# A change to a kernel

A Trainium2 kernel in raw Bass for eight cores. Each change is traced through the code before it is run; then its result is given, and at the end why.

## The kernel

This version passes the check below.

~~~python
from contextlib import ExitStack
import concourse.bass as bass
from concourse import mybir
P = 128
F32 = mybir.dt.float32
F32R = mybir.dt.float32r
I32 = mybir.dt.int32
U32 = mybir.dt.uint32
ALU = mybir.AluOpType
ACT = mybir.ActivationFunctionType
CORES = 8
N_FEAT = 32
DEPTH = 256
HALVES = DEPTH // P
N_DENSE = 16
TILES = 2
ROWS = TILES * P
LOOKED = (1, 6, 18, 23, 24)
N_LOOK = len(LOOKED)
GATHERED = tuple(f for f in range(N_FEAT) if f not in LOOKED)
F = len(GATHERED)
SLOTS = GATHERED + LOOKED
ROW_TILES = 8
CHUNKS = 2 * N_LOOK
CHUNK_TILES = ROW_TILES // 2
GATHERS = ROWS * F // P
UNITS = GATHERS // 2
UNIT = 2 * P
LAST_UNIT = UNITS - 1
assert UNITS * UNIT == ROWS * F
X_RING = 28
PACE = 200
STAGE_RING = 3
PART_RING = 5
ONEHOT_RING = 4
IDS_FIRST = 2
QUAD = P // N_FEAT
Q = P // QUAD
QUADS = TILES * Q
GROUP = 4
GROUPS = QUADS // GROUP
TILE_GROUPS = Q // GROUP
K_TILES = 4
B = 8
BLOCKS = ((8, 0), (16, 0), (24, 0), (24, 16))
SQUARES = (8, 24)
EARLY_BLOCKS, LATE_BLOCKS = (1, 2), (0, 3)
T_COLUMNS = (slice(16, 24), slice(24, 32), slice(0, 16))
T_PIECES = len(T_COLUMNS)
WARM_FIRST, WARM_LAST = 28, 8
LOOK_AT = {n: (2 * n, 2 * n + 1) for n in range(N_LOOK)}
DOTS_FROM = N_LOOK - 1
QUADS_A_STEP = 5
def quads_until(step):
    if step < DOTS_FROM:
        return 0
    whole = UNIT * min(step, UNITS) // F // QUAD
    return whole if step >= UNITS else min(whole, QUADS_A_STEP * (step - DOTS_FROM + 1))
def groups_until(step):
    return quads_until(step) // GROUP
FIRST_DONE = next(step for step in range(UNITS) if quads_until(step) >= Q)
STAGES = (None, None, "turn", "layer1a", "layer1b", "layer2", "layer3")
FIRST_TILE_AT = {FIRST_DONE + k: what for k, what in enumerate(STAGES)}
LAYER1_PARTS = {"layer1a": (0, 1), "layer1b": (2, 3)}
def by_dve(u):
    if u <= DOTS_FROM:
        return u in (DOTS_FROM - 2, DOTS_FROM)
    if FIRST_DONE < u <= FIRST_DONE + 2:
        return False
    return u % 2 == 0 and u != LAST_UNIT
def copied_by_dve(u):
    return sum(by_dve(v) or v == LAST_UNIT for v in range(u))
def copied_by_act(u):
    return sum(not by_dve(v) for v in range(u))
def unit_spans(u):
    spans, at = [], 0
    while at < UNIT:
        row, slot = divmod(UNIT * u + at, F)
        left = UNIT - at
        if slot or left < F:
            piece = (at, row, 1, slot, min(F - slot, left))
        else:
            piece = (at, row, left // F, 0, F)
        spans.append(piece)
        at += piece[2] * piece[4]
    return spans
def row_places():
    return [(q // Q, Q * j + q % Q) for q in range(QUADS) for j in range(QUAD)]
def operand_rows():
    def row(a, b):
        i, m = sorted((SLOTS[a], SLOTS[b]))
        return i * (2 * N_FEAT - i - 1) // 2 + (m - i - 1)
    n_pairs = N_FEAT * (N_FEAT - 1) // 2
    rows = []
    for m0, i0 in BLOCKS:
        for m in range(m0, m0 + B):
            for i in range(i0, i0 + 2 * B):
                if m == i:
                    rows.append(n_pairs + B * SQUARES.index(m0) + m - m0)
                elif m0 <= i < m:
                    rows.append(row(i - B, m - B))
                else:
                    rows.append(row(i, m))
    assert sorted(rows) == list(range(n_pairs + N_DENSE))
    return rows
def build(nc, ids, ids_looked, joined, tables, dense, w1, b1, w2, b2, w3, y):
    H1, H2 = w1.shape[2], w2.shape[2]
    M1, M2 = H1 // P, H2 // P
    TABLE_P = tables[0].shape[0]
    TABLE_SPLIT = TABLE_P // 16 * 16
    with ExitStack() as ctx:
        def sb(name, shape, dt=F32):
            return ctx.enter_context(nc.sbuf_tensor(name, shape, dt))
        def ps(name, shape):
            return ctx.enter_context(nc.psum_tensor(name, shape, F32))
        def sem(name):
            return ctx.enter_context(nc.semaphore(name))
        ids_sb = sb("ids_sb", [P, 2, GATHERS], I32)
        rows_sb = sb("rows_sb", [P, GATHERS], U32)
        X = sb("X", [P, X_RING, DEPTH])
        pace = sb("pace", [P, PACE])
        XT = sb("XT", [P, HALVES, ROWS, N_FEAT])
        ids_all = sb("ids_all", [P, N_LOOK, ROWS], I32)
        row_of = sb("row_of", [P, ROW_TILES])
        stage = [sb(f"stage{k}", [P, ROW_TILES, DEPTH]) for k in range(STAGE_RING)]
        def chunk_of(q):
            n, c = divmod(q, 2)
            return stage[n % STAGE_RING][0:TABLE_P, CHUNK_TILES * c:CHUNK_TILES * (c + 1), :]
        part_hi = [sb(f"part_hi{k}", [P, CHUNK_TILES, DEPTH], F32R) for k in range(PART_RING)]
        part_lo = [sb(f"part_lo{k}", [P, CHUNK_TILES, DEPTH], F32R) for k in range(PART_RING)]
        onehot = [sb(f"onehot{k}", [P, CHUNK_TILES, ROWS], F32R) for k in range(ONEHOT_RING)]
        Z = sb("Z", [P, N_FEAT, Q])
        T = sb("T", [P, 2, N_FEAT, N_FEAT // 2])
        TT = sb("TT", [P, K_TILES, P])
        h1 = sb("h1", [P, M1, P])
        h2 = sb("h2", [P, M2, P])
        y_sb = sb("y_sb", [1, TILES, P])
        dense_sb = sb("dense_sb", [P, TILES, N_DENSE])
        w1_sb = sb("w1_sb", [P, K_TILES, H1])
        w2_sb = sb("w2_sb", [P, M1, H2])
        w3_sb = sb("w3_sb", [P, M2])
        b1_sb = sb("b1_sb", [P, M1])
        b2_sb = sb("b2_sb", [P, M2])
        ident = sb("ident", [P, P])
        below = sb("below", [P, B, B])
        xt_ps = [ps(f"xt_ps{k}", [P, HALVES, UNIT]) for k in range(2)]
        dots_ps = [ps(f"dots_ps{k}", [P, GROUP, P]) for k in range(2)]
        def turned_rows(u, h):
            return xt_ps[h][:, 0, :] if u == LAST_UNIT else xt_ps[u % 2][:, h, :]
        banks = [ps(f"bank{k}", [P, 4, P]) for k in range(4)]
        look_ps = [[banks[2 * k + h][:, 0:2, :].rearrange("p a b -> p (a b)") for h in range(HALVES)] for k in range(2)]
        turn_banks = [banks[0:3], [xt_ps[0][:, :, :].rearrange("p h (k b) -> p (h k) b", b=P),
                                   dots_ps[0],
                                   xt_ps[1][:, :, :].rearrange("p h (k b) -> p (h k) b", b=P)]]
        TURNED_AT = {EARLY_BLOCKS[0]: (0, 0), EARLY_BLOCKS[1]: (1, 0), LATE_BLOCKS[0]: (2, 0), LATE_BLOCKS[1]: (2, 1)}
        H2_BANK = (0, 1)
        Y_BANK = 2
        WARM_BANK = 3
        ids_landed = sem("ids_landed")
        ids_all_landed = sem("ids_all_landed")
        ids_rest_landed = sem("ids_rest_landed")
        table_landed = [sem(f"table_landed{n}") for n in range(N_LOOK)]
        dense_landed = sem("dense_landed")
        w1_landed = sem("w1_landed")
        w2_landed = sem("w2_landed")
        small_landed = sem("small_landed")
        gathered = [sem(f"gathered{g}") for g in range(GATHERS)]
        paced = sem("paced")
        rows_ready = sem("rows_ready")
        row_of_ready = sem("row_of_ready")
        hi_ready = sem("hi_ready")
        lo_ready = sem("lo_ready")
        onehot_ready = sem("onehot_ready")
        looked_up = sem("looked_up")
        looked_stored = sem("looked_stored")
        ident_zeroed = sem("ident_zeroed")
        ident_ready = sem("ident_ready")
        below_ready = sem("below_ready")
        turned = sem("turned")
        xt_by_dve = sem("xt_by_dve")
        xt_by_act = sem("xt_by_act")
        dots_done = sem("dots_done")
        z_by_dve = sem("z_by_dve")
        z_by_act = sem("z_by_act")
        z_turned = sem("z_turned")
        squares_set = sem("squares_set")
        t_ready = sem("t_ready")
        c_turned = sem("c_turned")
        tt_by_dve = sem("tt_by_dve")
        tt_by_act = sem("tt_by_act")
        h1_summed = sem("h1_summed")
        h1_by_act = sem("h1_by_act")
        h1_by_dve = sem("h1_by_dve")
        h2_summed = sem("h2_summed")
        h2_by_act = sem("h2_by_act")
        h2_by_dve = sem("h2_by_dve")
        y_summed = sem("y_summed")
        y_ready = sem("y_ready")
        y_stored = sem("y_stored")
        block = ctx.enter_context(nc.Block())
        @block.sync
        def _(sp):
            def load_table(n):
                if n >= STAGE_RING:
                    sp.wait_ge(lo_ready, 2 * (n - STAGE_RING + 1))
                for rows in (slice(0, TABLE_SPLIT), slice(TABLE_SPLIT, TABLE_P)):
                    sp.dma_start(stage[n % STAGE_RING][rows, :, :], tables[n][rows, :, :]).then_inc(table_landed[n], 16)
            sp.dma_start(ids_sb[:, :, :], ids).then_inc(ids_landed, 16)
            def load_ids(n, end):
                sp.dma_start(ids_all[:, n:end, :],
                             ids_looked[:, n:end, :].broadcast_to([P, end - n, ROWS])).then_inc(ids_rest_landed if n else ids_all_landed, 16)
            load_ids(0, IDS_FIRST)
            load_table(0)
            load_ids(IDS_FIRST, N_LOOK)
            for n in range(1, N_LOOK):
                load_table(n)
            sp.dma_start(dense_sb[:, :, :], dense).then_inc(dense_landed, 16)
            sp.dma_start(w1_sb[:, :, :], w1).then_inc(w1_landed, 16)
            sp.dma_start(w2_sb[:, :, :], w2).then_inc(w2_landed, 16)
            sp.dma_start(b1_sb[:, :], b1).then_inc(small_landed, 16)
            sp.dma_start(b2_sb[:, :], b2).then_inc(small_landed, 16)
            sp.dma_start(w3_sb[:, :], w3).then_inc(small_landed, 16)
            sp.wait_ge(y_ready, TILES)
            sp.dma_start(y, y_sb[:, :, :].rearrange("o t b -> o (t b)")).then_inc(y_stored, 16)
            sp.wait_ge(y_stored, 16)
        @block.gpsimd
        def _(pool):
            pool.iota(row_of[:, :], pattern=[[1, ROW_TILES]], base=0, channel_multiplier=ROW_TILES,
                      allow_small_or_imprecise_dtypes=True).then_inc(row_of_ready, 1)
            pool.memset(ident[:, :], 0.0).then_inc(ident_zeroed, 1)
            pool.wait_ge(ident_zeroed, 1)
            pool.affine_select(out=ident[:, :], in_=ident[:, :], compare_op=ALU.not_equal, fill=1.0,
                               base=0, pattern=[[-1, P]], channel_multiplier=1).then_inc(ident_ready, 1)
            pool.memset(below[:, :, :], 1.0).then_inc(below_ready, 1)
            pool.wait_ge(below_ready, 1)
            pool.affine_select(out=below[:, :, :], in_=below[:, :, :], compare_op=ALU.is_gt, fill=0.0, base=0,
                               pattern=[[1, B], [-1, B]], channel_multiplier=0).then_inc(below_ready, 1)
            pool.wait_ge(rows_ready, 1)
            for g in range(GATHERS):
                if g > 0:
                    if g >= X_RING and g % 2 == 0:
                        pool.wait_ge(turned, (g - X_RING) // 2 + 1)
                    pool.memset(pace[:, :], 0.0).then_inc(paced, 1)
                    pool.wait_ge(paced, g)
                pool.indirect_dma_start(
                    X[:, g % X_RING, :], None, joined, bass.IndirectOffsetOnAxis(rows_sb[:, g:g + 1], 0)
                ).then_inc(gathered[g], 16)
        @block.tensor
        def _(pe):
            def wait_copied(u):
                if copied_by_dve(u):
                    pe.wait_ge(xt_by_dve, copied_by_dve(u))
                if copied_by_act(u):
                    pe.wait_ge(xt_by_act, copied_by_act(u))
            def turn_unit(u):
                if u >= 2:
                    wait_copied(u if u == LAST_UNIT else u - 1)
                for e in range(2):
                    g = 2 * u + e
                    pe.wait_ge(gathered[g], 16)
                    for h in range(HALVES):
                        last = pe.transpose(turned_rows(u, h)[:, e * P:(e + 1) * P], X[:, g % X_RING, h * P:(h + 1) * P],
                                            ident[:, :])
                last.then_inc(turned, 1)
            def keep_warm(turns):
                for _ in range(turns):
                    pe.transpose(banks[WARM_BANK][:, 0, :], ident[:, :], ident[:, :])
            def look_up(q):
                n, c = divmod(q, 2)
                pe.wait_ge(onehot_ready, q + 1)
                for part, ready in ((part_hi, hi_ready), (part_lo, lo_ready)):
                    pe.wait_ge(ready, q + 1)
                    for h in range(HALVES):
                        if c == 0 and n > 1 and part is part_hi:
                            pe.wait_ge(looked_stored, HALVES * (n - 2) + h + 1)
                        for r in range(CHUNK_TILES):
                            last = pe.matmul(look_ps[n % 2][h], part[q % PART_RING][0:TABLE_P, r, h * P:(h + 1) * P],
                                             onehot[q % ONEHOT_RING][0:TABLE_P, r, :],
                                             start=c == 0 and part is part_hi and r == 0,
                                             stop=c == 1 and part is part_lo and r == CHUNK_TILES - 1)
                        if part is part_lo:
                            last.then_inc(looked_up, 1)
            def dots(first, end):
                for q in range(first, end):
                    g, place = divmod(q, GROUP)
                    if q == 0:
                        pe.wait_ge(looked_stored, HALVES * N_LOOK)
                    if g >= 2 and place == 0:
                        pe.wait_ge(z_by_dve, g - 1)
                        pe.wait_ge(z_by_act, g - 1)
                    for h in range(HALVES):
                        rows = XT[:, h, QUAD * q:QUAD * (q + 1), :].rearrange("p b f -> p (b f)")
                        last = pe.matmul(dots_ps[g % 2][:, place, :], rows, rows,
                                         start=(h == 0), stop=(h == HALVES - 1))
                    if place == GROUP - 1:
                        last.then_inc(dots_done, 1)
            def turn_c(t, blocks):
                if t > 0:
                    pe.wait_ge(y_ready, t)
                for k in blocks:
                    bank, place = TURNED_AT[k]
                    m0, i0 = BLOCKS[k]
                    if k in EARLY_BLOCKS:
                        pe.wait_ge(z_turned, T_PIECES * t + EARLY_BLOCKS.index(k) + 1)
                    else:
                        pe.wait_ge(t_ready, t + 1)
                    pe.transpose(turn_banks[t][bank][:, place, :], T[:, i0 // (2 * B), m0:m0 + B, :].rearrange("p m i -> p (m i)"),
                                 ident[:, :]).then_inc(c_turned, 1)
            def layer1(t, m, blocks):
                for k in blocks:
                    if k in EARLY_BLOCKS:
                        pe.wait_ge(tt_by_act, len(EARLY_BLOCKS) * t + EARLY_BLOCKS.index(k) + 1)
                    else:
                        pe.wait_ge(tt_by_dve, t + 1)
                    last = pe.matmul(banks[m][:, m, :], w1_sb[:, k, m * P:(m + 1) * P], TT[:, k, :],
                                     start=(k == EARLY_BLOCKS[0]), stop=(k == LATE_BLOCKS[-1]))
                if LATE_BLOCKS[-1] in blocks:
                    last.then_inc(h1_summed, 1)
            def layer2(t):
                for k in range(M1):
                    if k == 0:
                        pe.wait_ge(h1_by_dve, M1 // 2 * t + 1)
                    pe.wait_ge((h1_by_act, h1_by_dve)[k % 2], M1 // 2 * t + k // 2 + 1)
                    for m in range(M2):
                        last = pe.matmul(banks[H2_BANK[m]][:, m, :], w2_sb[:, k, m * P:(m + 1) * P], h1[:, k, :],
                                         start=(k == 0), stop=(k == M1 - 1))
                        if k == M1 - 1:
                            last.then_inc(h2_summed, 1)
            def layer3(t):
                for k in range(M2):
                    pe.wait_ge((h2_by_act, h2_by_dve)[k], t + 1)
                    last = pe.matmul(banks[Y_BANK][0:1, 3, :], w3_sb[:, k:k + 1], h2[:, k, :],
                                     start=(k == 0), stop=(k == M2 - 1))
                last.then_inc(y_summed, 1)
            pe.wait_ge(ident_ready, 1)
            keep_warm(WARM_FIRST)
            for step in range(UNITS):
                for q in LOOK_AT.get(step, ()):
                    look_up(q)
                turn_unit(step)
                if quads_until(step) > quads_until(step - 1):
                    wait_copied(step)
                    dots(quads_until(step - 1), quads_until(step))
                what = FIRST_TILE_AT.get(step)
                if what == "turn":
                    turn_c(0, EARLY_BLOCKS + LATE_BLOCKS)
                if what == "layer1a":
                    pe.wait_ge(w1_landed, 16)
                    pe.wait_ge(w2_landed, 16)
                    pe.wait_ge(small_landed, 48)
                for m in LAYER1_PARTS.get(what, ()):
                    layer1(0, m, EARLY_BLOCKS + LATE_BLOCKS)
                if what == "layer2":
                    layer2(0)
                if what == "layer3":
                    layer3(0)
            wait_copied(UNITS)
            dots(quads_until(UNITS - 1), QUADS)
            keep_warm(WARM_LAST)
            turn_c(TILES - 1, EARLY_BLOCKS)
            for k in EARLY_BLOCKS:
                for m in range(M1):
                    layer1(TILES - 1, m, (k,))
                    if k == EARLY_BLOCKS[1] and m == 0:
                        turn_c(TILES - 1, LATE_BLOCKS)
            for m in range(M1):
                layer1(TILES - 1, m, LATE_BLOCKS)
            layer2(TILES - 1)
            layer3(TILES - 1)
        def copy_turned(engine_copy, u):
            for at, row, rows, slot, slots in unit_spans(u):
                done = engine_copy(XT[:, :, row:row + rows, slot:slot + slots],
                                   xt_ps[u % 2][:, :, at:at + rows * slots].rearrange("p h (b f) -> p h b f", f=slots))
            return done
        def copy_last_turned(engine_copy, h):
            for at, row, rows, slot, slots in unit_spans(LAST_UNIT):
                done = engine_copy(XT[:, h, row:row + rows, slot:slot + slots],
                                   turned_rows(LAST_UNIT, h)[:, at:at + rows * slots].rearrange("p (b f) -> p b f", f=slots))
            return done
        def copy_dots(engine_copy, g, samples):
            first = GROUP * g % Q
            for j in samples:
                own = slice(N_FEAT * j, N_FEAT * (j + 1))
                done = engine_copy(Z[own, :, first:first + GROUP].rearrange("p m q -> p q m"), dots_ps[g % 2][own, :, own])
            return done
        @block.vector
        def _(dve):
            def make_lo(q):
                dve.wait_ge(hi_ready, q + 1)
                dve.tensor_tensor(part_lo[q % PART_RING][0:TABLE_P], chunk_of(q),
                                  part_hi[q % PART_RING][0:TABLE_P].bitcast(F32), ALU.subtract).then_inc(lo_ready, 1)
            def make_onehot(q):
                n, c = divmod(q, 2)
                if n == IDS_FIRST and c == 0:
                    dve.wait_ge(ids_rest_landed, 16)
                if q >= ONEHOT_RING:
                    dve.wait_ge(looked_up, HALVES * (q - ONEHOT_RING + 1))
                rows = row_of[0:TABLE_P, CHUNK_TILES * c:CHUNK_TILES * (c + 1)].rearrange("p (r o) -> p r o", o=1)
                each = ids_all[0:TABLE_P, n:n + 1, :]
                shape = [TABLE_P, CHUNK_TILES, ROWS]
                dve.tensor_tensor(onehot[q % ONEHOT_RING][0:TABLE_P, :, :], each.broadcast_to(shape), rows.broadcast_to(shape),
                                  ALU.is_equal).then_inc(onehot_ready, 1)
            def group_dots(g):
                dve.wait_ge(dots_done, g + 1)
                copy_dots(dve.tensor_copy, g, range(0, QUAD // 2)).then_inc(z_by_dve, 1)
            def turn_z(t):
                dve.wait_ge(z_by_dve, TILE_GROUPS * (t + 1))
                dve.wait_ge(z_by_act, TILE_GROUPS * (t + 1))
                if t > 0:
                    dve.wait_ge(c_turned, K_TILES * t)
                for columns in T_COLUMNS:
                    dve.transpose(T[:, :, columns, :].rearrange("p c m i -> p m c i"), Z[:, columns, :]).then_inc(z_turned, 1)
                if t == 0:
                    dve.wait_ge(below_ready, 2)
                    dve.wait_ge(dense_landed, 16)
                dve.wait_ge(z_turned, T_PIECES * (t + 1))
                def square(m):
                    return T[:, m // (2 * B), m:m + B, m % (2 * B):m % (2 * B) + B]
                for m in SQUARES:
                    done = dve.copy_predicated(square(m), below[:, :, :].bitcast(U32), square(m - B))
                done.then_inc(squares_set, 1)
                dve.wait_ge(squares_set, t + 1)
                for s, m in enumerate(SQUARES):
                    half = T[:, m // (2 * B), :, :].rearrange("p m i -> p (m i)")
                    at = m * 2 * B + m % (2 * B)
                    diagonal = half[:, at:at + (B - 1) * (2 * B + 1) + 1:2 * B + 1]
                    done = dve.tensor_copy(diagonal, dense_sb[:, t, B * s:B * s + B])
                done.then_inc(t_ready, 1)
            def operand(t):
                dve.wait_ge(c_turned, K_TILES * (t + 1))
                dve.tensor_copy(TT[:, 0:K_TILES:3, :], turn_banks[t][2][:, 0:2, :]).then_inc(tt_by_dve, 1)
            def relu1(t, m):
                dve.wait_ge(h1_summed, M1 * t + m + 1)
                dve.tensor_scalar(h1[:, m, :], banks[m][:, m, :], b1_sb[:, m:m + 1], 0.0,
                                  ALU.add, ALU.max).then_inc(h1_by_dve, 1)
            def relu2(t):
                m = 1
                dve.wait_ge(h2_summed, M2 * t + m + 1)
                dve.tensor_scalar(h2[:, m, :], banks[H2_BANK[m]][:, m, :], b2_sb[:, m:m + 1], 0.0,
                                  ALU.add, ALU.max).then_inc(h2_by_dve, 1)
            dve.wait_ge(ids_landed, 16)
            dve.tensor_tensor(rows_sb[:, :], ids_sb[:, 0, :], ids_sb[:, 1, :], ALU.add).then_inc(rows_ready, 1)
            dve.wait_ge(row_of_ready, 1)
            dve.wait_ge(ids_all_landed, 16)
            make_onehot(0)
            make_onehot(1)
            make_lo(0)
            make_lo(1)
            for q in range(2, ONEHOT_RING):
                make_onehot(q)
                make_lo(q)
            for step in range(UNITS):
                if by_dve(step):
                    dve.wait_ge(turned, step + 1)
                    copy_turned(dve.tensor_copy, step).then_inc(xt_by_dve, 1)
                if step == LAST_UNIT:
                    dve.wait_ge(turned, step + 1)
                    copy_last_turned(dve.tensor_copy, 0).then_inc(xt_by_dve, 1)
                for q in LOOK_AT.get(step, ()):
                    if q + ONEHOT_RING < CHUNKS:
                        make_onehot(q + ONEHOT_RING)
                        make_lo(q + ONEHOT_RING)
                for g in range(groups_until(step - 1), groups_until(step)):
                    group_dots(g)
                    if g == TILE_GROUPS - 1:
                        turn_z(0)
                what = FIRST_TILE_AT.get(step)
                if what == "turn":
                    operand(0)
                if what == "layer1a":
                    dve.wait_ge(small_landed, 48)
                for m in LAYER1_PARTS.get(what, ()):
                    if m % 2 == 1:
                        relu1(0, m)
                if what == "layer2":
                    relu2(0)
            for g in range(groups_until(UNITS - 1), GROUPS):
                group_dots(g)
            turn_z(TILES - 1)
            operand(TILES - 1)
            for m in range(1, M1, 2):
                relu1(TILES - 1, m)
            relu2(TILES - 1)
        @block.scalar
        def _(act):
            def copy(dst, src):
                return act.activation(dst, src, ACT.Copy)
            def make_hi(q):
                act.wait_ge(table_landed[q // 2], 32)
                if q >= PART_RING:
                    act.wait_ge(looked_up, HALVES * (q - PART_RING + 1))
                copy(part_hi[q % PART_RING][0:TABLE_P], chunk_of(q)).then_inc(hi_ready, 1)
            def store_looked(n):
                for h in range(HALVES):
                    act.wait_ge(looked_up, HALVES * (2 * n + 1) + h + 1)
                    copy(XT[:, h, :, F + n], look_ps[n % 2][h]).then_inc(looked_stored, 1)
            def group_dots(g):
                act.wait_ge(dots_done, g + 1)
                if g == TILE_GROUPS:
                    act.wait_ge(z_turned, T_PIECES)
                copy_dots(copy, g, range(QUAD // 2, QUAD)).then_inc(z_by_act, 1)
            def operand(t):
                for e, k in enumerate(EARLY_BLOCKS):
                    act.wait_ge(c_turned, K_TILES * t + e + 1)
                    copy(TT[:, k, :], turn_banks[t][e][:, 0, :]).then_inc(tt_by_act, 1)
            def relu1(t, m):
                act.wait_ge(h1_summed, M1 * t + m + 1)
                act.activation(h1[:, m, :], banks[m][:, m, :], ACT.Relu,
                               bias=b1_sb[:, m:m + 1]).then_inc(h1_by_act, 1)
            def relu2(t):
                m = 0
                act.wait_ge(h2_summed, M2 * t + m + 1)
                act.activation(h2[:, m, :], banks[H2_BANK[m]][:, m, :], ACT.Relu,
                               bias=b2_sb[:, m:m + 1]).then_inc(h2_by_act, 1)
            def out(t):
                act.wait_ge(y_summed, t + 1)
                copy(y_sb[:, t, :], banks[Y_BANK][0:1, 3, :]).then_inc(y_ready, 1)
            for q in range(ONEHOT_RING):
                make_hi(q)
            for step in range(UNITS):
                for q in LOOK_AT.get(step, ()):
                    if q % 2 == 1:
                        store_looked(q // 2)
                if step == LAST_UNIT:
                    act.wait_ge(turned, step + 1)
                    copy_last_turned(copy, 1).then_inc(xt_by_act, 1)
                elif not by_dve(step):
                    act.wait_ge(turned, step + 1)
                    copy_turned(copy, step).then_inc(xt_by_act, 1)
                for q in LOOK_AT.get(step, ()):
                    if q + ONEHOT_RING < CHUNKS:
                        make_hi(q + ONEHOT_RING)
                for g in range(groups_until(step - 1), groups_until(step)):
                    group_dots(g)
                what = FIRST_TILE_AT.get(step)
                if what == "turn":
                    operand(0)
                if what == "layer1a":
                    act.wait_ge(small_landed, 48)
                for m in LAYER1_PARTS.get(what, ()):
                    if m % 2 == 0:
                        relu1(0, m)
                if what == "layer2":
                    relu2(0)
                if what == "layer3":
                    out(0)
            for g in range(groups_until(UNITS - 1), GROUPS):
                group_dots(g)
            operand(TILES - 1)
            for m in range(0, M1, 2):
                relu1(TILES - 1, m)
            relu2(TILES - 1)
            out(TILES - 1)
def kernel(**inputs):
    import numpy as np
    import concourse.bacc as bacc
    from concourse.bass_utils import run_bass_kernel_spmd
    nc = bacc.Bacc("TRN2", target_bir_lowering=False, num_devices=1)
    per_core = [{} for _ in range(CORES)]
    def given(name, parts):
        parts = [np.ascontiguousarray(a) for a in parts]
        for arrays, a in zip(per_core, parts):
            arrays[name] = a
        return nc.dram_tensor(name, parts[0].shape, mybir.dt.from_np(parts[0].dtype), kind="ExternalInput").ap()
    def same(name, a):
        return given(name, [np.ascontiguousarray(a)] * CORES)
    joined = [np.asarray(inputs[f"tbl_{f}"]) for f in GATHERED]
    before = np.cumsum([0] + [t.shape[0] for t in joined[:-1]]).astype(np.int32)
    def pairs(a):
        return a.reshape(GATHERS, P).T
    ids_in = np.asarray(inputs["ids"])
    assert ids_in.shape[0] == CORES * ROWS
    ids = ids_in[:, list(GATHERED)].reshape(CORES, ROWS, F)
    before = pairs(np.broadcast_to(before, (ROWS, F)))
    ids = given("ids", [np.stack([pairs(ids[c]), before], axis=1) for c in range(CORES)])
    ids_looked = given("ids_looked", list(ids_in[:, list(LOOKED)].reshape(CORES, ROWS, N_LOOK).transpose(0, 2, 1)[:, None]))
    joined = same("joined", np.concatenate(joined, axis=0))
    tables = [np.asarray(inputs[f"tbl_{f}"]) for f in LOOKED]
    tables = [same(f"tbl_{f}", t.reshape(-1, ROW_TILES, DEPTH)) for f, t in zip(LOOKED, tables)]
    tile, lane = np.array(row_places()).T
    dense_in = np.asarray(inputs["dense_ctx"]).reshape(CORES, ROWS, N_DENSE)
    dense = np.empty((CORES, P, TILES, N_DENSE), dense_in.dtype)
    dense[:, lane, tile] = dense_in
    dense = given("dense_ctx", list(dense))
    def by_partition(w):
        return w.reshape(-1, P, w.shape[1]).transpose(1, 0, 2)
    w1 = same("w1", by_partition(np.asarray(inputs["W_top1"])[operand_rows()]))
    b1 = same("b1", np.asarray(inputs["b_top1"]).reshape(-1, P).T)
    w2 = same("w2", by_partition(np.asarray(inputs["W_top2"])))
    b2 = same("b2", np.asarray(inputs["b_top2"]).reshape(-1, P).T)
    w3 = same("w3", np.asarray(inputs["W_top3"]).reshape(-1, P).T)
    y = nc.dram_tensor("y", (1, ROWS), F32, kind="ExternalOutput").ap()
    build(nc, ids, ids_looked, joined, tables, dense, w1, b1, w2, b2, w3, y)
    result = run_bass_kernel_spmd(nc, per_core, core_ids=list(range(CORES)))
    y = np.stack([r["y"][0] for r in result.results])
    return y[:, tile * P + lane].reshape(-1, 1)
~~~

## The check

Each version is built for the chip and then run in the instruction-level simulator with its race detector on. The run must end, and the outputs must be finite and agree with the reference within bounds. A version can fail by a data race, a semaphore race, a deadlock, NaN or inf, wrong values, a read of memory that it has not written, or a refusal by the build. The simulator fills memory that was never written with NaN and refuses most reads of bytes that still belong to an earlier tile.

## Change 1, to the kernel above

~~~diff
--- before.py
+++ after.py
@@ -13,8 +13,7 @@
 DEPTH = 256
 HALVES = DEPTH // P
 N_DENSE = 16
-TILES = 2
-ROWS = TILES * P
+ROWS = 2 * P
 LOOKED = (1, 6, 18, 23, 24)
 N_LOOK = len(LOOKED)
 GATHERED = tuple(f for f in range(N_FEAT) if f not in LOOKED)
@@ -29,17 +28,27 @@
 LAST_UNIT = UNITS - 1
 assert UNITS * UNIT == ROWS * F
 X_RING = 28
-PACE = 200
+PACE = 320
 STAGE_RING = 3
 PART_RING = 5
 ONEHOT_RING = 4
 IDS_FIRST = 2
 QUAD = P // N_FEAT
 Q = P // QUAD
-QUADS = TILES * Q
+QUADS = ROWS // QUAD
+TILE_QUADS = (Q, Q // 2, Q // 2)
+TILES = len(TILE_QUADS)
+TILE_END = tuple(sum(TILE_QUADS[:t + 1]) for t in range(TILES))
 GROUP = 4
 GROUPS = QUADS // GROUP
-TILE_GROUPS = Q // GROUP
+GROUPS_END = tuple(end // GROUP for end in TILE_END)
+assert TILE_END[-1] == QUADS
+def tile_of(q):
+    return next(t for t in range(TILES) if q < TILE_END[t])
+def first_of(t):
+    return TILE_END[t] - TILE_QUADS[t]
+def columns_of(t):
+    return QUAD * TILE_QUADS[t]
 K_TILES = 4
 B = 8
 BLOCKS = ((8, 0), (16, 0), (24, 0), (24, 16))
@@ -58,15 +67,17 @@
     return whole if step >= UNITS else min(whole, QUADS_A_STEP * (step - DOTS_FROM + 1))
 def groups_until(step):
     return quads_until(step) // GROUP
-FIRST_DONE = next(step for step in range(UNITS) if quads_until(step) >= Q)
-STAGES = (None, None, "turn", "layer1a", "layer1b", "layer2", "layer3")
-FIRST_TILE_AT = {FIRST_DONE + k: what for k, what in enumerate(STAGES)}
+DONE_AT = tuple(next(step for step in range(UNITS) if quads_until(step) >= TILE_END[t]) for t in range(TILES - 1))
+STAGES = ((None, None, "turn", "layer1a", "layer1b", "layer2", "layer3"),
+          (None, "turn", "layer1a", "layer1b", "layer2", "layer3"))
+TILE_AT = {DONE_AT[t] + k: (t, what) for t in range(TILES - 1) for k, what in enumerate(STAGES[t])}
+assert len(TILE_AT) == sum(len(stages) for stages in STAGES) and max(TILE_AT) < UNITS
 LAYER1_PARTS = {"layer1a": (0, 1), "layer1b": (2, 3)}
 def by_dve(u):
     if u <= DOTS_FROM:
         return u in (DOTS_FROM - 2, DOTS_FROM)
-    if FIRST_DONE < u <= FIRST_DONE + 2:
-        return False
+    if any(done < u <= done + 2 for done in DONE_AT):
+        return u == LAST_UNIT - 1
     return u % 2 == 0 and u != LAST_UNIT
 def copied_by_dve(u):
     return sum(by_dve(v) or v == LAST_UNIT for v in range(u))
@@ -85,7 +96,9 @@
         at += piece[2] * piece[4]
     return spans
 def row_places():
-    return [(q // Q, Q * j + q % Q) for q in range(QUADS) for j in range(QUAD)]
+    return [(tile_of(q), Q * j + q - first_of(tile_of(q))) for q in range(QUADS) for j in range(QUAD)]
+def y_index():
+    return [QUAD * first_of(t) + lane // Q * TILE_QUADS[t] + lane % Q for t, lane in row_places()]
 def operand_rows():
     def row(a, b):
         i, m = sorted((SLOTS[a], SLOTS[b]))
@@ -129,12 +142,14 @@
         part_hi = [sb(f"part_hi{k}", [P, CHUNK_TILES, DEPTH], F32R) for k in range(PART_RING)]
         part_lo = [sb(f"part_lo{k}", [P, CHUNK_TILES, DEPTH], F32R) for k in range(PART_RING)]
         onehot = [sb(f"onehot{k}", [P, CHUNK_TILES, ROWS], F32R) for k in range(ONEHOT_RING)]
-        Z = sb("Z", [P, N_FEAT, Q])
+        Z_first = sb("Z_first", [P, N_FEAT, Q])
+        Z_late = stage[STAGE_RING - 1][:, 0:N_FEAT * Q // DEPTH, :].rearrange("p r (m q) -> p (r m) q", q=Q)
+        Z = (Z_first, Z_first, Z_late)
         T = sb("T", [P, 2, N_FEAT, N_FEAT // 2])
         TT = sb("TT", [P, K_TILES, P])
         h1 = sb("h1", [P, M1, P])
         h2 = sb("h2", [P, M2, P])
-        y_sb = sb("y_sb", [1, TILES, P])
+        y_sb = sb("y_sb", [1, ROWS])
         dense_sb = sb("dense_sb", [P, TILES, N_DENSE])
         w1_sb = sb("w1_sb", [P, K_TILES, H1])
         w2_sb = sb("w2_sb", [P, M1, H2])
@@ -149,7 +164,7 @@
             return xt_ps[h][:, 0, :] if u == LAST_UNIT else xt_ps[u % 2][:, h, :]
         banks = [ps(f"bank{k}", [P, 4, P]) for k in range(4)]
         look_ps = [[banks[2 * k + h][:, 0:2, :].rearrange("p a b -> p (a b)") for h in range(HALVES)] for k in range(2)]
-        turn_banks = [banks[0:3], [xt_ps[0][:, :, :].rearrange("p h (k b) -> p (h k) b", b=P),
+        turn_banks = [banks[0:3], banks[0:3], [xt_ps[0][:, :, :].rearrange("p h (k b) -> p (h k) b", b=P),
                                    dots_ps[0],
                                    xt_ps[1][:, :, :].rearrange("p h (k b) -> p (h k) b", b=P)]]
         TURNED_AT = {EARLY_BLOCKS[0]: (0, 0), EARLY_BLOCKS[1]: (1, 0), LATE_BLOCKS[0]: (2, 0), LATE_BLOCKS[1]: (2, 1)}
@@ -221,7 +236,7 @@
             sp.dma_start(b2_sb[:, :], b2).then_inc(small_landed, 16)
             sp.dma_start(w3_sb[:, :], w3).then_inc(small_landed, 16)
             sp.wait_ge(y_ready, TILES)
-            sp.dma_start(y, y_sb[:, :, :].rearrange("o t b -> o (t b)")).then_inc(y_stored, 16)
+            sp.dma_start(y, y_sb[:, :]).then_inc(y_stored, 16)
             sp.wait_ge(y_stored, 16)
         @block.gpsimd
         def _(pool):
@@ -312,7 +327,7 @@
                         pe.wait_ge(tt_by_act, len(EARLY_BLOCKS) * t + EARLY_BLOCKS.index(k) + 1)
                     else:
                         pe.wait_ge(tt_by_dve, t + 1)
-                    last = pe.matmul(banks[m][:, m, :], w1_sb[:, k, m * P:(m + 1) * P], TT[:, k, :],
+                    last = pe.matmul(banks[m][:, m, 0:columns_of(t)], w1_sb[:, k, m * P:(m + 1) * P], TT[:, k, 0:columns_of(t)],
                                      start=(k == EARLY_BLOCKS[0]), stop=(k == LATE_BLOCKS[-1]))
                 if LATE_BLOCKS[-1] in blocks:
                     last.then_inc(h1_summed, 1)
@@ -322,14 +337,15 @@
                         pe.wait_ge(h1_by_dve, M1 // 2 * t + 1)
                     pe.wait_ge((h1_by_act, h1_by_dve)[k % 2], M1 // 2 * t + k // 2 + 1)
                     for m in range(M2):
-                        last = pe.matmul(banks[H2_BANK[m]][:, m, :], w2_sb[:, k, m * P:(m + 1) * P], h1[:, k, :],
+                        last = pe.matmul(banks[H2_BANK[m]][:, m, 0:columns_of(t)], w2_sb[:, k, m * P:(m + 1) * P],
+                                         h1[:, k, 0:columns_of(t)],
                                          start=(k == 0), stop=(k == M1 - 1))
                         if k == M1 - 1:
                             last.then_inc(h2_summed, 1)
             def layer3(t):
                 for k in range(M2):
                     pe.wait_ge((h2_by_act, h2_by_dve)[k], t + 1)
-                    last = pe.matmul(banks[Y_BANK][0:1, 3, :], w3_sb[:, k:k + 1], h2[:, k, :],
+                    last = pe.matmul(banks[Y_BANK][0:1, 3, 0:columns_of(t)], w3_sb[:, k:k + 1], h2[:, k, 0:columns_of(t)],
                                      start=(k == 0), stop=(k == M2 - 1))
                 last.then_inc(y_summed, 1)
             pe.wait_ge(ident_ready, 1)
@@ -337,23 +353,25 @@
             for step in range(UNITS):
                 for q in LOOK_AT.get(step, ()):
                     look_up(q)
-                turn_unit(step)
+                if step != LAST_UNIT:
+                    turn_unit(step)
                 if quads_until(step) > quads_until(step - 1):
                     wait_copied(step)
                     dots(quads_until(step - 1), quads_until(step))
-                what = FIRST_TILE_AT.get(step)
+                t, what = TILE_AT.get(step, (0, None))
                 if what == "turn":
-                    turn_c(0, EARLY_BLOCKS + LATE_BLOCKS)
-                if what == "layer1a":
+                    turn_c(t, EARLY_BLOCKS + LATE_BLOCKS)
+                if what == "layer1a" and t == 0:
                     pe.wait_ge(w1_landed, 16)
                     pe.wait_ge(w2_landed, 16)
                     pe.wait_ge(small_landed, 48)
                 for m in LAYER1_PARTS.get(what, ()):
-                    layer1(0, m, EARLY_BLOCKS + LATE_BLOCKS)
+                    layer1(t, m, EARLY_BLOCKS + LATE_BLOCKS)
                 if what == "layer2":
-                    layer2(0)
+                    layer2(t)
                 if what == "layer3":
-                    layer3(0)
+                    layer3(t)
+            turn_unit(LAST_UNIT)
             wait_copied(UNITS)
             dots(quads_until(UNITS - 1), QUADS)
             keep_warm(WARM_LAST)
@@ -378,11 +396,15 @@
                                    turned_rows(LAST_UNIT, h)[:, at:at + rows * slots].rearrange("p (b f) -> p b f", f=slots))
             return done
         def copy_dots(engine_copy, g, samples):
-            first = GROUP * g % Q
+            t = tile_of(GROUP * g)
+            first = GROUP * g - first_of(t)
             for j in samples:
                 own = slice(N_FEAT * j, N_FEAT * (j + 1))
-                done = engine_copy(Z[own, :, first:first + GROUP].rearrange("p m q -> p q m"), dots_ps[g % 2][own, :, own])
+                done = engine_copy(Z[t][own, :, first:first + GROUP].rearrange("p m q -> p q m"), dots_ps[g % 2][own, :, own])
             return done
+        def lanes_of(t, ap, packed=False):
+            step = TILE_QUADS[t] if packed else Q
+            return ap.rearrange("p k (j q) -> p k j q", q=step)[:, :, :, 0:TILE_QUADS[t]]
         @block.vector
         def _(dve):
             def make_lo(q):
@@ -404,12 +426,12 @@
                 dve.wait_ge(dots_done, g + 1)
                 copy_dots(dve.tensor_copy, g, range(0, QUAD // 2)).then_inc(z_by_dve, 1)
             def turn_z(t):
-                dve.wait_ge(z_by_dve, TILE_GROUPS * (t + 1))
-                dve.wait_ge(z_by_act, TILE_GROUPS * (t + 1))
+                dve.wait_ge(z_by_dve, GROUPS_END[t])
+                dve.wait_ge(z_by_act, GROUPS_END[t])
                 if t > 0:
                     dve.wait_ge(c_turned, K_TILES * t)
                 for columns in T_COLUMNS:
-                    dve.transpose(T[:, :, columns, :].rearrange("p c m i -> p m c i"), Z[:, columns, :]).then_inc(z_turned, 1)
+                    dve.transpose(T[:, :, columns, :].rearrange("p c m i -> p m c i"), Z[t][:, columns, :]).then_inc(z_turned, 1)
                 if t == 0:
                     dve.wait_ge(below_ready, 2)
                     dve.wait_ge(dense_landed, 16)
@@ -428,15 +450,16 @@
                 done.then_inc(t_ready, 1)
             def operand(t):
                 dve.wait_ge(c_turned, K_TILES * (t + 1))
-                dve.tensor_copy(TT[:, 0:K_TILES:3, :], turn_banks[t][2][:, 0:2, :]).then_inc(tt_by_dve, 1)
+                dve.tensor_copy(lanes_of(t, TT[:, 0:K_TILES:3, 0:columns_of(t)], packed=True),
+                                lanes_of(t, turn_banks[t][2][:, 0:2, :])).then_inc(tt_by_dve, 1)
             def relu1(t, m):
                 dve.wait_ge(h1_summed, M1 * t + m + 1)
-                dve.tensor_scalar(h1[:, m, :], banks[m][:, m, :], b1_sb[:, m:m + 1], 0.0,
+                dve.tensor_scalar(h1[:, m, 0:columns_of(t)], banks[m][:, m, 0:columns_of(t)], b1_sb[:, m:m + 1], 0.0,
                                   ALU.add, ALU.max).then_inc(h1_by_dve, 1)
             def relu2(t):
                 m = 1
                 dve.wait_ge(h2_summed, M2 * t + m + 1)
-                dve.tensor_scalar(h2[:, m, :], banks[H2_BANK[m]][:, m, :], b2_sb[:, m:m + 1], 0.0,
+                dve.tensor_scalar(h2[:, m, 0:columns_of(t)], banks[H2_BANK[m]][:, m, 0:columns_of(t)], b2_sb[:, m:m + 1], 0.0,
                                   ALU.add, ALU.max).then_inc(h2_by_dve, 1)
             dve.wait_ge(ids_landed, 16)
             dve.tensor_tensor(rows_sb[:, :], ids_sb[:, 0, :], ids_sb[:, 1, :], ALU.add).then_inc(rows_ready, 1)
@@ -453,27 +476,28 @@
                 if by_dve(step):
                     dve.wait_ge(turned, step + 1)
                     copy_turned(dve.tensor_copy, step).then_inc(xt_by_dve, 1)
-                if step == LAST_UNIT:
-                    dve.wait_ge(turned, step + 1)
-                    copy_last_turned(dve.tensor_copy, 0).then_inc(xt_by_dve, 1)
                 for q in LOOK_AT.get(step, ()):
                     if q + ONEHOT_RING < CHUNKS:
                         make_onehot(q + ONEHOT_RING)
                         make_lo(q + ONEHOT_RING)
                 for g in range(groups_until(step - 1), groups_until(step)):
                     group_dots(g)
-                    if g == TILE_GROUPS - 1:
-                        turn_z(0)
-                what = FIRST_TILE_AT.get(step)
+                    if g == 0:
+                        dve.memset(Z_late[:, :, TILE_QUADS[-1]:], 0.0)
+                    if g + 1 in GROUPS_END:
+                        turn_z(GROUPS_END.index(g + 1))
+                t, what = TILE_AT.get(step, (0, None))
                 if what == "turn":
-                    operand(0)
-                if what == "layer1a":
+                    operand(t)
+                if what == "layer1a" and t == 0:
                     dve.wait_ge(small_landed, 48)
                 for m in LAYER1_PARTS.get(what, ()):
                     if m % 2 == 1:
-                        relu1(0, m)
+                        relu1(t, m)
                 if what == "layer2":
-                    relu2(0)
+                    relu2(t)
+            dve.wait_ge(turned, UNITS)
+            copy_last_turned(dve.tensor_copy, 0).then_inc(xt_by_dve, 1)
             for g in range(groups_until(UNITS - 1), GROUPS):
                 group_dots(g)
             turn_z(TILES - 1)
@@ -496,35 +520,33 @@
                     copy(XT[:, h, :, F + n], look_ps[n % 2][h]).then_inc(looked_stored, 1)
             def group_dots(g):
                 act.wait_ge(dots_done, g + 1)
-                if g == TILE_GROUPS:
+                if g == GROUPS_END[0]:
                     act.wait_ge(z_turned, T_PIECES)
                 copy_dots(copy, g, range(QUAD // 2, QUAD)).then_inc(z_by_act, 1)
             def operand(t):
                 for e, k in enumerate(EARLY_BLOCKS):
                     act.wait_ge(c_turned, K_TILES * t + e + 1)
-                    copy(TT[:, k, :], turn_banks[t][e][:, 0, :]).then_inc(tt_by_act, 1)
+                    copy(lanes_of(t, TT[:, k:k + 1, 0:columns_of(t)], packed=True),
+                         lanes_of(t, turn_banks[t][e][:, 0:1, :])).then_inc(tt_by_act, 1)
             def relu1(t, m):
                 act.wait_ge(h1_summed, M1 * t + m + 1)
-                act.activation(h1[:, m, :], banks[m][:, m, :], ACT.Relu,
+                act.activation(h1[:, m, 0:columns_of(t)], banks[m][:, m, 0:columns_of(t)], ACT.Relu,
                                bias=b1_sb[:, m:m + 1]).then_inc(h1_by_act, 1)
             def relu2(t):
                 m = 0
                 act.wait_ge(h2_summed, M2 * t + m + 1)
-                act.activation(h2[:, m, :], banks[H2_BANK[m]][:, m, :], ACT.Relu,
+                act.activation(h2[:, m, 0:columns_of(t)], banks[H2_BANK[m]][:, m, 0:columns_of(t)], ACT.Relu,
                                bias=b2_sb[:, m:m + 1]).then_inc(h2_by_act, 1)
             def out(t):
                 act.wait_ge(y_summed, t + 1)
-                copy(y_sb[:, t, :], banks[Y_BANK][0:1, 3, :]).then_inc(y_ready, 1)
+                copy(y_sb[:, QUAD * first_of(t):QUAD * TILE_END[t]], banks[Y_BANK][0:1, 3, 0:columns_of(t)]).then_inc(y_ready, 1)
             for q in range(ONEHOT_RING):
                 make_hi(q)
             for step in range(UNITS):
                 for q in LOOK_AT.get(step, ()):
                     if q % 2 == 1:
                         store_looked(q // 2)
-                if step == LAST_UNIT:
-                    act.wait_ge(turned, step + 1)
-                    copy_last_turned(copy, 1).then_inc(xt_by_act, 1)
-                elif not by_dve(step):
+                if step != LAST_UNIT and not by_dve(step):
                     act.wait_ge(turned, step + 1)
                     copy_turned(copy, step).then_inc(xt_by_act, 1)
                 for q in LOOK_AT.get(step, ()):
@@ -532,18 +554,20 @@
                         make_hi(q + ONEHOT_RING)
                 for g in range(groups_until(step - 1), groups_until(step)):
                     group_dots(g)
-                what = FIRST_TILE_AT.get(step)
+                t, what = TILE_AT.get(step, (0, None))
                 if what == "turn":
-                    operand(0)
-                if what == "layer1a":
+                    operand(t)
+                if what == "layer1a" and t == 0:
                     act.wait_ge(small_landed, 48)
                 for m in LAYER1_PARTS.get(what, ()):
                     if m % 2 == 0:
-                        relu1(0, m)
+                        relu1(t, m)
                 if what == "layer2":
-                    relu2(0)
+                    relu2(t)
                 if what == "layer3":
-                    out(0)
+                    out(t)
+            act.wait_ge(turned, UNITS)
+            copy_last_turned(copy, 1).then_inc(xt_by_act, 1)
             for g in range(groups_until(UNITS - 1), GROUPS):
                 group_dots(g)
             operand(TILES - 1)
@@ -579,7 +603,7 @@
     tables = [same(f"tbl_{f}", t.reshape(-1, ROW_TILES, DEPTH)) for f, t in zip(LOOKED, tables)]
     tile, lane = np.array(row_places()).T
     dense_in = np.asarray(inputs["dense_ctx"]).reshape(CORES, ROWS, N_DENSE)
-    dense = np.empty((CORES, P, TILES, N_DENSE), dense_in.dtype)
+    dense = np.zeros((CORES, P, TILES, N_DENSE), dense_in.dtype)
     dense[:, lane, tile] = dense_in
     dense = given("dense_ctx", list(dense))
     def by_partition(w):
@@ -593,4 +617,4 @@
     build(nc, ids, ids_looked, joined, tables, dense, w1, b1, w2, b2, w3, y)
     result = run_bass_kernel_spmd(nc, per_core, core_ids=list(range(CORES)))
     y = np.stack([r["y"][0] for r in result.results])
-    return y[:, tile * P + lane].reshape(-1, 1)
+    return y[:, y_index()].reshape(-1, 1)
~~~

### Trace

1. The hunks, in order.
- Constants: `TILE_QUADS = (Q, Q // 2, Q // 2)` makes three tiles. `PACE` goes 200→320.
- Schedule: `DONE_AT`, `TILE_AT` and `by_dve` are redrawn. `row_places` changes and `y_index` is new.
- Buffers: `Z` becomes `Z_first`, `Z_first`, `Z_late`, the last a view of `stage[2]`. `y_sb` becomes `[1, ROWS]`, `dense_sb` three tiles wide, and `turn_banks` has three entries.
- PE: layers use `0:columns_of(t)`. The last `turn_unit` moves behind the loop.
- DVE: a memset of `Z_late`, `turn_z` keyed on `GROUPS_END`, and `lanes_of` in `operand`. The last copy moves behind the loop.
- ACT: the same moves, plus a changed `y_sb` slice.
- Host: `dense` is zero-filled, and the output is taken by `y_index()`.

2. Numbers. F=27, UNITS=27, LAST_UNIT=26, QUADS=64, TILE_END=(32,48,64), GROUPS_END=(8,12,16). `quads_until` gives 5 at step 4, 30 at 13, 33 at 14, 47 at 20, 49 at 21, 52 at 22, 59 at 25 and 61 at 26. So DONE_AT=(14,21). Tile 0 holds steps 14–20 and tile 1 steps 21–26: turn at 22, layer3 at 26. That is 13 distinct keys with a maximum of 26, so both asserts hold.

3. Do the copy counts still meet the waits? `by_dve` is true for 2, 4, 6, 8, 10, 12, 14, 18, 20, 24. Unit 25 lies outside both windows and is odd, so ACT copies it. DVE makes 10 increments in the loop plus one at the end, and `copied_by_dve(27)` = 11. ACT makes 16 plus one, and `copied_by_act(27)` = 17. They agree.

4. Can the moved last unit deadlock? PE at step 26 runs `wait_copied(26)`, dots 59 and 60, then `layer3(1)`, then `turn_unit(26)`. ACT at step 26 does `group_dots(14)` and `out(1)`, and only then `act.wait_ge(turned, UNITS)`. DVE does `group_dots(14)`, then the same wait. Quad 60 opens group 15 and needs both z counts at 14, whose groups finish by step 25. `turn_unit(26)` waits for all 26 earlier copies before it writes `xt_ps[0]` and `xt_ps[1]`, so unit 25 is out of its bank. No cycle.

5. Middle trip, steps 21–23. PE finishes group 11 and starts quad 48, waiting z≥11. DVE does `group_dots(11)`, then `turn_z(1)`, which waits 12, 12 and `c_turned` 4 (given at step 16). At step 22 PE runs `turn_c(1)`: `y_ready`≥1 (from `out(0)` at step 20), `z_turned`≥4 and 5, `t_ready`≥2. ACT copies unit 22 before its `operand(1)`, so PE's `wait_copied(23)` is met independently of step 23. DVE copies unit 24 first in step 24, before `relu1(1, 3)`. Each wait points backwards.

6. `Z_late` is `stage[2][:, 0:4, :]`, 4·256 = 32·32 floats, which merges contiguously. Does anything still need table 2? With five tables only n=2 uses that slot; n=3 and 4 load slots 0 and 1. Its readers are chunks 4 and 5: `make_hi` on ACT and `make_lo` on DVE, both in step 0. `make_lo(5)` waits `hi_ready` 6, hence after the load and ACT's reads. The memset follows on DVE at group 0, in step 4. ACT's first write comes at group 12, behind `dots_done`; PE had waited `lo_ready` 6 in `look_up(5)` and z_by_dve≥11 at quad 48, an increment later than the memset. These accesses are ordered.

7. Who writes all of `Z_late` before `turn_z(2)` reads it? The four samples cover 128 partitions, columns 0:16 from groups 12–15. The memset covers columns 16:32 on all partitions, including rows above TABLE_P that no table wrote. The memset carries no semaphore, and the Trainium skill warns that the DVE's drain does not make a same-engine read after write safe. Here `turn_z(2)` waits `z_by_dve` 16, raised by later DVE copies; the skill states that ACT/DVE are strict FIFO, and each increment fires on completion. Fifteen later DVE groups separate memset from read. Closed by that wait.

8. Does tile 1 overwrite `Z_first` too early? Group 8's ACT copies wait `z_turned` 3. DVE's own come after its transposes in queue order, with `dve.wait_ge(z_turned, T_PIECES * (t + 1))` already passed. Columns 16:32 keep finite tile 0 values, and dense there is zero, so T's unused lanes are finite. Tile 2 writes elsewhere, so it needs no such wait.

9. Lanes. For t=1, TT `0:64` splits as j=4, q=16; the source splits 128 as 4×32 and takes `0:16`. Both sides are [P,2,4,16] on DVE and [P,1,4,16] on ACT. TT column 16j+q feeds 64-wide matmuls, relus and `y_sb[:, 128:192]` (t=2: 192:256). `y_index` gives 4·32 + 16·j + q for tile 1 and 4·48 + 16·j + q for tile 2. `row_places` enumerates row 4q+j with lane 32j+q−first, matching the Z partitions and `dense`. Values line up.

10. PSUM for tiles 1 and 2. `turn_c(1)` reuses banks 0–2 after `y_ready` 1, by which time tile 0's h2 and y have been read. `layer1(1, 0)` starts in bank 0 after `tt_by_act` 3; m=0 passes through every k, so banks 1 and 2 are also drained before m=1 and m=2. `layer2(1)` waits h1_by_dve and h1_by_act up to 4 each. `keep_warm` in bank 3 follows those waits. `turn_c(2)` waits `y_ready` 2 and uses `xt_ps` and `dots_ps[0]`, whose readers finished before `z_turned` 7. T's reuse is guarded by `c_turned` 8. Groups open together sit in different banks.

11. Space per partition, in bytes: X 28672, pace 1280, XT 65536, ids 648, ids_all 5120, row_of 32, stage 24576, parts 40960, onehot 16384, Z_first 4096, T 4096, TT 2048, h1 2048, h2 1024, y_sb 1024, dense 192, w1 8192, w2 4096, w3 and biases 32, ident and below 768. This takes H1=512 (four layer1 parts) and H2=256 (two relu2 engines). The total is 210,824, growth 544. The Trainium skill puts usable space at about 208 KiB, which leaves about 2,000 bytes. It fits.

12. Operands: the memset is fp32 SBUF on DVE, the transposes keep 32×32 blocks, and the matmuls shrink to 64 columns. All are legal. The SP store waits `y_ready` 3 before reading all of `y_sb`.

13. Forecast: no fault survives. The riskiest access is `turn_z(2)` reading `Z_late`, closed by `dve.wait_ge(z_by_dve, GROUPS_END[t])` and, for the table load and ACT's old stage reads, by the `hi_ready` wait in `make_lo`. A pass is expected, with remaining doubt over the builder's exact space accounting.

Verdict before the run: it passes the check (chance of passing: 88 in 100).

### Result

The version passed the check. It also gave the right result on a Trainium2 chip.

## Why change 1 passed

A near version read memory that it had not written, or went out of bounds:

~~~text
RuntimeError: Attempt to read data for sbuf tensor stage2 (id: 15) accessed memory that's partially uninitialized
~~~

From that version to this one:

~~~diff
--- before.py
+++ after.py
@@ -483,4 +483,6 @@
                 for g in range(groups_until(step - 1), groups_until(step)):
                     group_dots(g)
+                    if g == 0:
+                        dve.memset(Z_late[:, :, TILE_QUADS[-1]:], 0.0)
                     if g + 1 in GROUPS_END:
                         turn_z(GROUPS_END.index(g + 1))
~~~

The easiest place to break is `turn_z(2)`. Its transposes read `Z[t][:, columns, :]`, all 32 columns of `Z_late`, while the last tile has only 16 quads. `copy_dots` therefore fills columns 0 to 15 on all four sample ranges, from groups 12 to 15. `Z_late` lies over `stage2`, where the table load writes only partitions `0:TABLE_P`.

Columns 16 to 31 are written in full only by `dve.memset(Z_late[:, :, TILE_QUADS[-1]:], 0.0)`. The near version differs by that memset and its `if g == 0:` alone, and its message names `stage2` as partially uninitialized. The likely pair is a tile 2 transpose reading columns 16 to 31 on the partitions above `TABLE_P`, which no table wrote; the message names no instruction, and the value of `TABLE_P` is not printed.

The memset's place also holds. On the vector engine it follows `make_lo(5)`, which waits `hi_ready` 6, so the load and all scalar reads of table 2 are over. `turn_z(2)` waits `z_by_dve` 16, raised by copies later than the memset on a strict FIFO engine, as the Trainium skill states.

The deciding rule is the check's: every byte that a vector-engine transpose reads must have been written, even in lanes that `lanes_of` later drops. `Z_first` needs no memset, because tile 0 fills all 32 columns.

The trace in hindsight. The forecast was right. Step 7 decided it: it asked who writes all of `Z_late`, gave columns 0 to 15 to groups 12 to 15 and columns 16 to 31 to the memset, and named the rows above `TABLE_P`. The near run confirms that need. Step 6 gave the order against table 2's readers. The recount gives the same copy counts 11 and 17, 13 schedule keys, and 210,824 bytes with about 2,000 left. Step 11 inferred H1 and H2 from the code's part counts, since their shapes are not printed. The pass settles the doubt over builder space.

To carry over. When a smaller tile reuses a full-width buffer laid over another tensor, check who writes every column and partition that a full-width read takes, including lanes dropped later, and that the fill comes after the old tensor's last reader.
